# A change to a kernel

A Trainium2 kernel in raw Bass. Each change is traced through the code before it is run; then its result is given, and at the end why.

## The inputs

From the reference program:

~~~python
kernel_name = 'mk_macaron_d1_jaxref_r8_615368'
_drawn_inputs = setup_inputs
def setup_inputs(seed: int=0):
    np.random.seed(seed)
    _w = jnp.asarray
    def _L0_attn_setup():
        import jax, jax.numpy as jnp
        import numpy as np
        EPS = 1e-05
        NUM_HEADS = 16
        FEATURE_DIM = 16
        CHUNK = 64
        def _phi(x):
            f = x.shape[-1]
            return (x[..., :, None] * x[..., None, :]).reshape(*x.shape[:-1], f * f)
        key = jax.random.key(seed)
        ks = jax.random.split(key, 5)
        b, l, d = (4, 256, 128)
        h, f = (NUM_HEADS, FEATURE_DIM)
        hd = d // h
        scale = 0.02
        return {'hidden_states': jax.random.normal(ks[0], (b, l, d), jnp.float32), 'Wq': jax.random.normal(ks[1], (d, h * f), jnp.float32) * scale, 'Wk': jax.random.normal(ks[2], (d, h * f), jnp.float32) * scale, 'Wv': jax.random.normal(ks[3], (d, h * hd), jnp.float32) * scale, 'Wo': jax.random.normal(ks[4], (h * hd, d), jnp.float32) * scale}
    _L0_attn_in = _L0_attn_setup()
    def _L0_ffn_setup():
        import jax, jax.numpy as jnp
        import numpy as np
        K = 2
        CAP_FACTOR = 1.25
        key = jax.random.key(seed)
        ks = jax.random.split(key, 6)
        B, T, C, H, E = (8, 256, 128, 512, 8)
        return {'x': jax.random.normal(ks[0], (B, T, C), dtype=jnp.float32), 'Wr': jax.random.normal(ks[1], (C, E), dtype=jnp.float32) * 0.02, 'W1': jax.random.normal(ks[2], (E, C, H), dtype=jnp.float32) * 0.02, 'b1': jax.random.normal(ks[3], (E, H), dtype=jnp.float32) * 0.02, 'W2': jax.random.normal(ks[4], (E, H, C), dtype=jnp.float32) * 0.02, 'b2': jax.random.normal(ks[5], (E, C), dtype=jnp.float32) * 0.02}
    _L0_ffn_in = _L0_ffn_setup()
    _d = {'L0_attn_hidden_states': _L0_attn_in['hidden_states'], 'L0_attn_Wq': _L0_attn_in['Wq'], 'L0_attn_Wk': _L0_attn_in['Wk'], 'L0_attn_Wv': _L0_attn_in['Wv'], 'L0_attn_Wo': _L0_attn_in['Wo'], 'L0_ffn_Wr': _L0_ffn_in['Wr'], 'L0_ffn_W1': _L0_ffn_in['W1'], 'L0_ffn_b1': _L0_ffn_in['b1'], 'L0_ffn_W2': _L0_ffn_in['W2'], 'L0_ffn_b2': _L0_ffn_in['b2']}
    _x0 = _d['L0_attn_hidden_states']
    _d['L0_attn_hidden_states'] = jax.random.normal(jax.random.fold_in(jax.random.key(seed), 1), (8, 256, 128), dtype=_x0.dtype)
    del _x0
    return _d
def setup_inputs(seed=0):
    import zlib
    import numpy as np
    out = dict(_drawn_inputs(seed))
    spreads = {}
    factors = {'L0_attn_Wq': 6.404,
     'L0_attn_Wk': 6.228,
     'L0_attn_Wv': 4.762,
     'L0_attn_Wo': 4.704,
     'L0_ffn_Wr': 4.659,
     'L0_ffn_W1': 5.232,
     'L0_ffn_b1': 8.0,
     'L0_ffn_W2': 4.298,
     'L0_ffn_b2': 8.0}
    for name, (base, spread) in spreads.items():
        noise = np.random.default_rng([zlib.crc32(name.encode()), seed]).standard_normal(out[name].shape)
        drawn = base * np.exp(spread * noise) if base else spread * noise
        out[name] = jnp.asarray(drawn.astype(out[name].dtype))
    for name, factor in factors.items():
        out[name] = (out[name] * factor).astype(out[name].dtype)
    return out
~~~

## The kernel

This version passes the check below. Parts that the changes do not touch are left out, as marked.

~~~python
import concourse.bass as bass
from concourse import mybir
from contextlib import ExitStack
P = 128
B, T, C = 8, 256, 128
E, HID, K_TOP = 8, 512, 2
CAP = int(T / E * 1.25)
HEADS, F, HD = 16, 16, C // 16
TT = T // P
NT = B * TT
GB = 4
NG = B // GB
GT = GB * TT
SLOTS = E * CAP
KT = 3
SP_ = KT * P
GS = GB * CAP
HC = HID // P
NP = B // 2
PT = 2 * T
PTT = 2 * TT
LN_RING = 4
VW = 32
W1_RING = 7
LN_EPS = 1e-5
DEN_EPS = 1e-5
BIG = 1e30
HEAD_ORDER = [0, 2, 4, 6, 1, 3, 5, 7, 8, 10, 12, 14, 9, 11, 13, 15]
A_RING = 6
MISC = ("bt", "xt", "lg", "ps", "ot", "pw", "dph", "dpl", "yt", "cb", "qk", "v", "ox", "oT", "wo")
def weave(main, *sides):
    behind = [[] for _ in main]
    for start, every, stages in sides:
        for j, stage in enumerate(stages):
            behind[min(int(start + j * every), len(main) - 1)].append(stage)
    out = []
    for entry, extra in zip(main, behind):
        out += entry + extra
    return out
def stage_order():
    def norm(which, pair):
        return [("ln1", which, pair), ("ln2", which, pair)]
    def choose(l, g):
        return [("lg", l, g), ("c1", l, g), ("c2", l, g), ("sm", l, g), ("ps", l, g)]
    def spread(l, g):
        return [("ot", l, g, i) for i in range(GB)] + [("pw", l, g)]
    def dispatch(l, g):
        return [(kind, l, g, i) for i in range(GB) for kind in ("dph", "dpl")]
    def combine(l, g):
        yt, cb = ([(kind, l, g, i) for i in range(GB)] for kind in ("yt", "cb"))
        return [yt[0], yt[1], yt[2], cb[0], yt[3], cb[1], cb[2], cb[3]]
    def heads(p):
        return [("qk", p, w, c) for w in range(2) for c in range(2)]
    def experts(l, g):
        main = [[("up", l, g, 0)]]
        for e in range(E):
            if e + 1 < E:
                main.append([("up", l, g, e + 1)])
            main.append([("down", l, g, e)])
        return main
    order = [("bt",)]
    order += [("ln1", 0, 0), ("ln1", 0, 1), ("ln2", 0, 0), ("xt", 0, 0), ("ln2", 0, 1), ("xt", 0, 1)]
    order += choose(0, 0) + spread(0, 0) + [("ln1", 0, 2), ("ln1", 0, 3)] + dispatch(0, 0)
    order += weave(experts(0, 0), (0, 1, [("ln2", 0, 2), ("ln2", 0, 3)]), (2, 1, [("xt", 0, 2), ("xt", 0, 3)]),
                   (4, 1, choose(0, 1)), (10, .7, spread(0, 1)), (13, .4, dispatch(0, 1)))
    order += weave(experts(0, 1), (0, .8, combine(0, 0)), (6, 1, norm(1, 0)), (7, 1, [("xt", 1, 0)]), (8, 1, heads(0)),
                   (8, 1, norm(1, 1)), (12, 1, [("ld", 0), ("v", 0), ("v", 1), ("xt", 1, 1)]))
    main = []
    for n in range(B * HEADS // 2):
        main.append([("sc",) + divmod(n, HEADS // 2)])
        if n >= 3 and n % 2:
            b, q = divmod((n - 3) // 2, HEADS // 4)
            main[-1] += [("av", b, q)] + ([("xe", b, q // 2)] if q % 2 else [])
    sides = [(0, 1, [("ld", 1)]), (0, 1, heads(1)), (4, 1, [("v", 2), ("v", 3)]), (0, 1, combine(0, 1)),
             (6, 1, norm(1, 2)), (9, 1, [("xt", 1, 2)]), (10, 2, heads(2)), (10, 1, norm(1, 3)),
             (20, 1, [("xt", 1, 3)]), (22, 2, heads(3))]
    for b in range(B):
        if b >= 2:
            sides.append((8 * (b - 1) - 1, 1, [("ld", b)]))
        if b >= 4:
            sides.append((8 * (b - 3) + 2, 1, [("v", b)]))
        if b < B - 1:
            sides.append((8 * (b + 1) + 3, 2, [("ox", b), ("oT", b), ("wo", b)]))
    sides += [(25, 1, norm(2, 0)), (28, 1, [("xt", 2, 0)]), (40, 1, norm(2, 1)), (43, 1, [("xt", 2, 1)]),
              (44, 1, choose(1, 0)), (49, 1, spread(1, 0)), (55, 1, dispatch(1, 0)), (56, 1, norm(2, 2))]
    order += weave(main, *sides)
    order += [("av", B - 1, HEADS // 4 - 1), ("xe", B - 1, 1)]
    order += weave(experts(1, 0), (0, 1, [("ox", B - 1), ("oT", B - 1), ("wo", B - 1)]), (1, 1, [("xt", 2, 2)]),
                   (2, 1, norm(2, 3)), (5, 1, [("xt", 2, 3)]), (6, 1, choose(1, 1)), (11, .5, spread(1, 1)),
                   (13, .4, dispatch(1, 1)))
    order += weave(experts(1, 1), (0, .8, combine(1, 0)))
    order += combine(1, 1)
    return order
def macaron_program(nc, x_in, wq_in, wk_in, wv_in, wo_in, wr_in, w1_in, b1_in, w2_in, b2_in, out):
    f32, f16, i32 = mybir.dt.float32, mybir.dt.float16, mybir.dt.int32
    ALU, ACT, AX = mybir.AluOpType, mybir.ActivationFunctionType, mybir.AxisListType
    ORDER = stage_order()
    nth, seen, count_of = {}, {}, {}
    item = {}
    for s in ORDER:
        nth[s] = seen.get(s[0], 0)
# ... lines 102 to 105 left out
    def before(stage, kind):
        return count_of[stage].get(kind, 0)
    ctx = ExitStack()
    with ctx:
        def sb(name, shape, dt=f32):
            return ctx.enter_context(nc.sbuf_tensor(name, shape, dt))
        def sem(name):
            return ctx.enter_context(nc.semaphore(name))
# ... lines 114 to 123 left out
        lg = sb("lg", [P, GT, E])
# ... lines 125 to 136 left out
        oh = sb("oh", [P, GT, SP_], f16)
# ... lines 138 to 140 left out
        xe = sb("xe", [P, 2, 2, E, GS], f16)
# ... lines 142 to 149 left out
        wsm = sb("wsm", [P, 2, 8 + 3 * 256 - 128], f16)
        wo = sb("wo", [P, C])
        qk16 = sb("qk16", [P, 2, 2, 2, PT], f16)
        stack = sb("stack", [P, 2, 2, HEADS, T], f16)
        amat = sb("amat", [P, A_RING, 2, T + P])
        wsml = amat[:, 0, :, :].rearrange("p h c -> p (h c)")[:, 0:648]
# ... lines 156 to 166 left out
        ones16 = sb("ones16", [P, P], f16)
# ... lines 168 to 172 left out
        psS = ctx.enter_context(nc.psum_tensor("psS", [P, 4, 512], f32))
        psY = ctx.enter_context(nc.psum_tensor("psY", [P, 2, 512], f32))
        psM = ctx.enter_context(nc.psum_tensor("psM", [P, 2, 512], f32))
        scr = nc.dram_tensor("qk_parts", [NP, 2, 2, HEADS * F, PT], f16, kind="Internal").ap()
        x_loaded = [sem(f"x_loaded{c}") for c in range(4)]
        wr_loaded, wqkv_loaded = sem("wr_loaded"), sem("wqkv_loaded")
        bias_loaded = sem("bias_loaded")
        w1_loaded = [sem(f"w1_loaded{c}") for c in range(E)]
        w2_loaded = [sem(f"w2_loaded{c}") for c in range(E)]
        wo_loaded = sem("wo_loaded")
        eps_made, consts_made = sem("eps_made"), sem("consts_made")
        zeros_made = sem("zeros_made")
        wsm_hi, wsm_split = sem("wsm_hi"), sem("wsm_split")
        w1_hi, w1_split = sem("w1_hi"), sem("w1_split")
        bank_ready = [sem(f"bank_ready{c}") for c in range(2)]
        bank_taken = [sem(f"bank_taken{c}") for c in range(2)]
        var_ready, std_ready, x_split = sem("var_ready"), sem("std_ready"), sem("x_split")
        diff_ready, exp_ready = sem("diff_ready"), sem("exp_ready")
        sel_ready, prob_split, oh_ready = sem("sel_ready"), sem("prob_split"), sem("oh_ready")
        h_ready, h_taken = sem("h_ready"), sem("h_taken")
# ... lines 193 to 196 left out
        stack_loaded = [sem(f"stack_loaded{c}") for c in range(2)]
# ... lines 198 to 201 left out
        def wait_ready(eng, stage):
            k = item[stage]
            eng.wait_ge(bank_ready[k % 2], k // 2 + 1)
        def wait_taken(eng, stage):
            k = item[stage]
            eng.wait_ge(bank_taken[k % 2], k // 2 + 1)
        def bank(stage):
            return psM[:, item[stage] % 2, :]
        def bank16(stage):
            return bank(stage).bitcast(f16)
        def taken(stage):
            return bank_taken[item[stage] % 2]
        def token_parts(which, p):
            if which == 1:
                return xa[:, :, :, :], xTa[:, :, :, :]
            q = slice(PTT * (p % 2), PTT * (p % 2 + 1))
            return xf[:, p // 2, :, q, :], xTf[:, :, q, :]
        def parity(l, g):
            return (l * NG + g) % 2
        WR, WQ, WV = slice(0, 8), (8, 264), 520
        block = ctx.enter_context(nc.Block())
        @block.sync
        def _(sp):
            for c in range(4):
                sp.dma_start(x[:, 4 * c:4 * c + 4, :],
                             x_in[2 * c:2 * c + 2].rearrange("b (t p) c -> p (b t) c", p=P)).then_inc(x_loaded[c], 16)
                if c == 0:
                    sp.dma_start(wsml[:, WR], wr_in).then_inc(wr_loaded, 16)
                    sp.dma_start(bias_rows[0:E * HC, :], b1_in.rearrange("e (h c) -> (e h) c", c=P)).then_inc(bias_loaded, 16)
                    sp.dma_start(bias_rows[E * HC:, :], b2_in).then_inc(bias_loaded, 16)
            sp.dma_start(wsml[:, 8:264], wq_in).then_inc(wqkv_loaded, 16)
            sp.dma_start(wsml[:, 264:520], wk_in).then_inc(wqkv_loaded, 16)
            sp.dma_start(wsml[:, 520:648], wv_in).then_inc(wqkv_loaded, 16)
            sp.dma_start(wo[:, :], wo_in).then_inc(wo_loaded, 16)
            for e in range(E):
                if e >= W1_RING:
                    sp.wait_ge(w1_split, e - W1_RING + 1)
                sp.dma_start(w1s[:, e % W1_RING, :], w1_in[e]).then_inc(w1_loaded[e], 16)
                sp.dma_start(w2[:, e, :, :], w2_in[e].rearrange("(h p) c -> p h c", p=P)).then_inc(w2_loaded[e], 16)
            n_stored = 0
            for s in ORDER:
                if s[0] == "qk":
                    _, p, w, c = s
                    wait_taken(sp, s)
                    sp.dma_start(scr[p, w, :, c * P:(c + 1) * P, :].rearrange("a r t -> r a t"),
                                 qk16[:, w, c, :, :]).then_inc(qk_stored[2 * w + c], 16)
                elif s[0] == "ld":
                    b = s[1]
                    p = b // 2
                    for c in range(4):
                        sp.wait_ge(qk_stored[c], 16 * (p + 1))
                    if b >= 2:
                        sp.wait_ge(s_ready, (b - 1) * HEADS // 2)
                    for w in range(2):
                        for r in range(4):
                            part = (r % 2) if w == 0 else (r // 2)
                            src = scr[p, w, part, :, (b % 2) * T:(b % 2 + 1) * T].rearrange("(h f) t -> f h t", f=F)
                            sp.dma_start(stack[r * F:(r + 1) * F, b % 2, w, :, :], src).then_inc(stack_loaded[b % 2], 16)
                elif s[0] == "cb" and s[1] == 1:
                    _, _, g, i = s
                    wait_taken(sp, s)
                    b = g * GB + i
                    sp.dma_start(out[b].rearrange("(t p) c -> p t c", p=P),
                                 x[:, TT * b:TT * b + TT, :]).then_inc(stored, 16)
                    n_stored += 1
            sp.wait_ge(stored, 16 * n_stored)
        @block.gpsimd
        def _(pool):
            steps = [0]
            def link(ins):
                steps[0] += 1
                ins.then_inc(pool_step, 1)
                pool.wait_ge(pool_step, steps[0])
            pool.memset(eps[:, :], LN_EPS).then_inc(eps_made, 1)
            pool.memset(ident16[:, :], 0.0)
            pool.memset(ones16[:, :], 1.0)
            pool.iota(iota_i[:, :], pattern=[[1, CAP]], base=1, channel_multiplier=0)
            pool.iota(rank_i[:, :, :], pattern=[[0, GT], [-1, E]], base=E, channel_multiplier=0)
            link(pool.memset(ident[:, :], 0.0))
            pool.affine_select(out=ident16[:, :], in_=ident16[:, :], pattern=[[-1, P]], compare_op=ALU.not_equal,
                               fill=1.0, base=0, channel_multiplier=1)
            pool.affine_select(out=ident[:, :], in_=ident[:, :], pattern=[[-1, P]], compare_op=ALU.not_equal,
                               fill=1.0, base=0, channel_multiplier=1)
            pool.affine_select(out=upper16[:, :], in_=ones16[:, :], pattern=[[1, P]], compare_op=ALU.is_gt,
                               fill=0.0, base=0, channel_multiplier=-1)
            pool.tensor_copy(iota[:, :], iota_i[:, :])
            pool.tensor_copy(rank[:, :, :], rank_i[:, :, :]).then_inc(consts_made, 1)
            pool.memset(oh[:, :, SLOTS:], 0.0)
            pm = pmask[:, :].rearrange("p (b k a e) -> p b k a e", b=GB, k=KT, a=2)
            link(pool.memset(pmask[:, :], 1.0))
            link(pool.affine_select(out=pm, in_=pm, pattern=[[0, GB], [P, KT], [0, 2], [-CAP, E]],
                                    compare_op=ALU.is_ge, fill=0.0, base=0, channel_multiplier=1))
            last = pool.affine_select(out=pm, in_=pm, pattern=[[0, GB], [-P, KT], [0, 2], [CAP, E]],
                                      compare_op=ALU.is_gt, fill=0.0, base=CAP, channel_multiplier=-1)
            last.then_inc(consts_made, 1)
            def split_small(n, cols):
                pool.wait_ge(wsm_hi, n)
                pool.tensor_tensor(wsm[:, 1, cols], wsml[:, cols], wsm[:, 0, cols], ALU.subtract).then_inc(wsm_split, 1)
            split_small(1, WR)
            for e in range(E):
                pool.wait_ge(w1_hi, e + 1)
                pool.tensor_tensor(w1[:, 1, e, :], w1s[:, e % W1_RING, :], w1[:, 0, e, :], ALU.subtract).then_inc(w1_split, 1)
            pool.memset(yT[:, :, :, SLOTS:], 0.0).then_inc(zeros_made, 1)
            split_small(2, slice(8, 648))
            pool.wait_ge(wsm_split, 2)
            link(pool.memset(stack[4 * F:, :, :, :, :], 0.0))
            link(pool.memset(vst[:, :, :, :, :], 0.0))
            pool.memset(vst[:, :, :, :, 2 * HD:2 * HD + 1], 1.0)
            pool.memset(vst[:, :, :, :, VW + 2 * HD + 1:VW + 2 * HD + 2], 1.0).then_inc(zeros_made, 1)
            for s in ORDER:
                if s[0] == "sc":
                    n = nth[s]
                    pool.wait_ge(s_taken, n + 1)
                    d = amat[:, n % A_RING, :, 0:2 * P].rearrange("p h (c t) -> p h c t", t=P)
                    pool.affine_select(out=d, in_=d, pattern=[[0, 2], [0, 2], [1, P]], compare_op=ALU.is_ge,
                                       fill=0.0, base=0, channel_multiplier=-1).then_inc(a_ready, 1)
        @block.scalar
        def _(act):
            act.wait_ge(eps_made, 1)
            act.activation(warm[:, :], eps[:, :], ACT.Sqrt)
            act.wait_ge(wr_loaded, 16)
            act.activation(wsm[:, 0, WR], wsml[:, WR], ACT.Copy).then_inc(wsm_hi, 1)
            def split_w1(e):
                act.wait_ge(w1_loaded[e], 16)
                act.activation(w1[:, 0, e, :], w1s[:, e % W1_RING, :], ACT.Copy).then_inc(w1_hi, 1)
            n_w1 = 0
            for s in ORDER:
                kind = s[0]
                n = nth[s]
                if kind == "ln1":
                    act.wait_ge(var_ready, n + 1)
                    act.activation(std[:, n % LN_RING, :], meanvar[:, n % LN_RING, :, 1], ACT.Sqrt,
                                   bias=eps[:, :]).then_inc(std_ready, 1)
                elif kind == "c1":
                    act.wait_ge(diff_ready, n + 1)
                    act.activation(lexp[:, :, :], ldiff[:, :, :], ACT.Exp).then_inc(exp_ready, 1)
                elif kind == "up":
                    _, l, g, e = s
                    if n >= 2:
                        act.wait_ge(y_ready, n - 1)
                    if n == 0:
                        wait_taken(act, ("bt",))
                    for c in range(HC):
                        if c % 2 == 0:
                            act.wait_ge(h_ready, 2 * n + c // 2 + 1)
                        ins = act.activation(hid[:, n % 2, c, :], psS[:, 2 * (n % 2) + c // 2, (c % 2) * GS:(c % 2 + 1) * GS],
                                             ACT.Relu, bias=biasT[:, e * HC + c:e * HC + c + 1])
                    ins.then_inc(h_taken, 1)
                elif kind == "down":
                    _, l, g, e = s
                    if n == 0:
                        act.wait_ge(zeros_made, 1)
                    act.wait_ge(y_ready, n + 1)
                    act.activation(yT[:, parity(l, g), :, e * CAP:(e + 1) * CAP],
                                   psY[:, n % 2, 0:GS].rearrange("p (b c) -> p b c", b=GB), ACT.Identity,
                                   bias=biasT[:, E * HC + e:E * HC + e + 1]).then_inc(y_taken, 1)
                elif kind == "yt":
                    i = s[3]
                    wait_taken(act, s)
                    act.activation(y16[:, 0, i, :], yp[:, n % 2, :], ACT.Copy).then_inc(yh_ready, 1)
                elif kind == "qk":
                    _, p, w, c = s
                    wait_ready(act, s)
                    if p:
                        act.wait_ge(qk_stored[2 * w + c], 16 * p)
                    act.activation(qk16[:, w, c, 0, :], bank(s), ACT.Copy, scale=F ** -0.5 if w == 0 else 1.0)\
                        .then_inc(qk_hi, 1)
                elif kind == "sc":
                    act.wait_ge(s_ready, n + 1)
                    if n >= A_RING:
                        act.wait_ge(av_done, (n - A_RING) // 2 + 1)
                    act.activation(amat[:, n % A_RING, :, :], psS[:, 2 * (n % 2):2 * (n % 2) + 2, 0:T + P], ACT.Square)\
                        .then_inc(s_taken, 1)
                elif kind == "oT":
                    wait_ready(act, s)
                    act.activation(oT[:, :], bank(s)[:, 0:T], ACT.Copy).then_inc(taken(s), 1)
                if s in (("ln1", 0, 1), ("c1", 0, 0), ("c2", 0, 0), ("sm", 0, 0), ("dph", 0, 0, 0)):
                    for _ in range(1 if s[0] == "ln1" else 2 if s[0] in ("c1", "c2") else 1):
                        split_w1(n_w1)
                        n_w1 += 1
                elif s == ("dph", 0, 0, 2):
                    split_w1(n_w1)
                    n_w1 += 1
                    act.wait_ge(wqkv_loaded, 48)
                    act.activation(wsm[:, 0, 8:648], wsml[:, 8:648], ACT.Copy).then_inc(wsm_hi, 1)
            assert n_w1 == E
        @block.vector
        def _(dve):
            steps = [0]
            def link(ins):
                steps[0] += 1
                ins.then_inc(dve_step, 1)
                dve.wait_ge(dve_step, steps[0])
            def over_experts(t):
                return t[:, :].unsqueeze(2).broadcast_to([P, GT, E])
            dve.wait_ge(consts_made, 1)
            for s in ORDER:
                kind = s[0]
                n = nth[s]
                if kind == "bt":
                    wait_ready(dve, s)
                    dve.tensor_copy(biasT[:, :], bank(s)[:, 0:E * HC + E]).then_inc(taken(s), 1)
                elif kind == "ln1":
                    _, which, p = s
                    if which == 0:
                        dve.wait_ge(x_loaded[p], 16)
                    else:
                        for b in (2 * p, 2 * p + 1):
                            wait_taken(dve, ("cb", 0, b // GB, b % GB) if which == 1 else ("wo", b))
                    for i in range(PTT):
                        ins = dve.bn_stats(stats[:, n % LN_RING, i, :], x[:, PTT * p + i, :])
# ... lines 413 to 461 left out
                elif kind == "sm":
# ... lines 463 to 467 left out
                    link(dve.tensor_copy(p16[:, :, 0, :], prob[:, :, :]))
                    dve.tensor_tensor(p16[:, :, 1, :], prob[:, :, :], p16[:, :, 0, :], ALU.subtract).then_inc(prob_split, 1)
                elif kind == "ps":
                    wait_ready(dve, s)
                    dve.scalar_tensor_tensor(out=key[:, :, :, :].rearrange("p a b e -> p (a b e)"),
                                             in0=bank(s)[:, 0:GT * E], scalar=1.0,
                                             in1=sel[:, :, :, :].rearrange("p a b e -> p (a b e)"),
                                             op0=ALU.add, op1=ALU.mult).then_inc(taken(s), 1)
                    wait_taken(dve, s)
                    for i in range(GB):
                        dve.tensor_tensor(
                            oh[:, TT * i:TT * i + TT, 0:SLOTS].rearrange("p a (e c) -> p a e c", e=E),
                            iota[:, :].unsqueeze(1).unsqueeze(1).broadcast_to([P, TT, E, CAP]),
                            key[:, :, i, :].unsqueeze(3).broadcast_to([P, TT, E, CAP]),
                            ALU.is_equal).then_inc(oh_ready, 1)
                elif kind == "pw":
                    _, l, g = s
                    if n == 0:
                        dve.wait_ge(consts_made, 2)
                    wait_ready(dve, s)
                    pm = yp[:, 0, 0:GB * KT * 2 * E]
                    if before(s, "yt"):
                        dve.wait_ge(yl_ready, before(s, "yt"))
                    dve.tensor_tensor(pm, bank(s)[:, 0:GB * KT * 2 * E], pmask[:, :], ALU.mult).then_inc(taken(s), 1)
                    wait_taken(dve, s)
                    link(dve.tensor_reduce(pslot[:, parity(l, g), :], pm.rearrange("p (s a) -> p s a", a=2 * E), AX.X, ALU.add))
                elif kind == "ot":
                    _, l, g, i = s
                    wait_ready(dve, s)
                    dve.tensor_copy(ohT[:, parity(l, g), i, :, :].rearrange("p k t -> p (k t)"),
                                    bank16(s)[:, 0:KT * T]).then_inc(taken(s), 1)
                elif kind in ("dph", "dpl"):
                    _, l, g, i = s
                    wait_ready(dve, s)
                    dve.tensor_copy(xe[:, parity(l, g), int(kind == "dpl"), :, i * CAP:(i + 1) * CAP],
                                    bank(s)[:, 0:SLOTS].rearrange("p (e c) -> p e c", e=E)).then_inc(taken(s), 1)
                elif kind == "yt":
                    _, l, g, i = s
                    wait_ready(dve, s)
                    if n >= 2:
                        dve.wait_ge(yl_ready, n - 1)
                    u = parity(l, g)
                    dve.tensor_tensor(yp[:, n % 2, :].rearrange("p (k c) -> p k c", k=KT),
                                      bank(s)[:, 0:SP_].rearrange("p (k c) -> p k c", k=KT),
                                      pslot[:, u, KT * i:KT * i + KT].unsqueeze(2).broadcast_to([P, KT, C]),
                                      ALU.mult).then_inc(taken(s), 1)
                    dve.wait_ge(yh_ready, n + 1)
                    dve.tensor_tensor(y16[:, 1, i, :], yp[:, n % 2, :], y16[:, 0, i, :], ALU.subtract).then_inc(yl_ready, 1)
                elif kind == "cb":
                    _, l, g, i = s
                    t = g * GT + TT * i
                    wait_ready(dve, s)
                    xt = x[:, t:t + TT, :].rearrange("p t c -> p (t c)")
                    dve.tensor_tensor(xt, bank(s)[:, 0:T], xt, ALU.add).then_inc(taken(s), 1)
                elif kind == "qk":
                    _, p, w, c = s
                    dve.wait_ge(qk_hi, n + 1)
                    dve.scalar_tensor_tensor(out=qk16[:, w, c, 1, :], in0=bank(s), scalar=F ** -0.5 if w == 0 else 1.0,
                                             in1=qk16[:, w, c, 0, :], op0=ALU.mult, op1=ALU.subtract).then_inc(taken(s), 1)
                elif kind == "v":
                    b = s[1]
# ... lines 529 to 532 left out
                    for a in range(2):
                        c0 = a * (VW + HD)
                        ins = dve.tensor_copy(vst[:, b % 4, :, :, c0:c0 + HD], v[:, :, :, a, :])
                    ins.then_inc(taken(s), 1)
                elif kind == "xe":
                    _, b, half = s
                    dve.wait_ge(av_done, 4 * b + 2 * half + 2)
                    dve.tensor_copy(xy[:, b % 2, half, :], psY[:, half, 0:T]).then_inc(xy_taken, 1)
                elif kind == "ox":
# ... lines 542 to 545 left out
                    dve.tensor_tensor(onorm[:, :, :].rearrange("p t (g a d) -> p (t g) a d", a=2, d=HD),
                                      r[:, :, 0:2 * HD].rearrange("p g (a d) -> p g a d", a=2),
                                      rden[:, :, :].unsqueeze(3).broadcast_to([P, 16, 2, HD]), ALU.mult).then_inc(taken(s), 1)
                elif kind == "wo":
                    b = s[1]
                    wait_ready(dve, s)
                    xt = x[:, TT * b:TT * b + TT, :].rearrange("p t c -> p (t c)")
                    dve.tensor_tensor(xt, bank(s)[:, 0:T], xt, ALU.add).then_inc(taken(s), 1)
        @block.tensor
        def _(pe):
            mm = pe.matmul
            def take_bank(stage):
                k = item[stage]
                if k >= 2:
                    pe.wait_ge(bank_taken[k % 2], k // 2)
            def three(dst, lhs, rhs):
                mm(dst, lhs(0), rhs(0), start=True, stop=False)
                mm(dst, lhs(0), rhs(1), start=False, stop=False)
                return mm(dst, lhs(1), rhs(0), start=False, stop=True)
            pe.wait_ge(consts_made, 1)
            for s in ORDER:
                kind = s[0]
                n = nth[s]
                if kind in MISC:
                    take_bank(s)
                    m = bank(s)
                last = None
                if kind == "bt":
                    pe.wait_ge(bias_loaded, 32)
                    nb = E * HC + E
                    last = pe.transpose(m[:, 0:nb], bias_rows[:, :], ident[0:nb, 0:nb])
                elif kind == "xt":
                    pe.wait_ge(x_split, nth[("ln2",) + s[1:]] + 1)
                    src = token_parts(*s[1:])[0]
                    m16 = bank16(s)
# ... lines 581 to 584 left out
                elif kind == "lg":
                    _, l, g = s
                    wait_taken(pe, ("xt", 2 * l, 2 * g))
                    wait_taken(pe, ("xt", 2 * l, 2 * g + 1))
                    if n == 0:
                        pe.wait_ge(wsm_split, 1)
                    for t in range(GT):
                        for a in range(2):
                            last = mm(m[:, t * 2 * E:(t + 1) * 2 * E], xTf[:, a, t, :], wsm[:, :, WR],
                                      start=(a == 0), stop=(a == 1))
                elif kind == "ps":
                    pe.wait_ge(sel_ready, n + 1)
                    w = GB * E
                    mm(m[:, 0:w], upper16[:, :], sel[:, 0, :, :], start=True, stop=True)
                    mm(m[:, w:2 * w], ones16[:, :], sel[:, 0, :, :], start=True, stop=False)
                    last = mm(m[:, w:2 * w], upper16[:, :], sel[:, 1, :, :], start=False, stop=True)
                elif kind == "ot":
                    i = s[3]
                    pe.wait_ge(oh_ready, n + 1)
                    m16 = bank16(s)
                    for k in range(KT):
                        for t in range(TT):
                            o = (k * TT + t) * P
                            last = pe.transpose(m16[:, o:o + P], oh[:, TT * i + t, k * P:(k + 1) * P], ident16[:, :])
                elif kind == "pw":
                    pe.wait_ge(prob_split, n + 1)
                    for i in range(GB):
                        for k in range(KT):
                            o = (i * KT + k) * 2 * E
                            for t in range(TT):
                                last = mm(m[:, o:o + 2 * E], oh[:, TT * i + t, k * P:(k + 1) * P],
                                          p16[:, TT * i + t, :, :], start=(t == 0), stop=(t == TT - 1))
                elif kind in ("dph", "dpl"):
                    i = s[3]
                    for t in range(TT):
                        last = mm(m[:, 0:SLOTS], xf[:, parity(*s[1:3]), int(kind == "dpl"), TT * i + t, :], oh[:, TT * i + t, 0:SLOTS],
                                  start=(t == 0), stop=(t == TT - 1))
                elif kind == "up":
                    _, l, g, e = s
                    u = parity(l, g)
                    if e == 0:
                        for i in range(GB):
                            wait_taken(pe, ("dph", l, g, i))
                            wait_taken(pe, ("dpl", l, g, i))
                    if n < E:
                        pe.wait_ge(w1_split, e + 1)
# ... lines 631 to 639 left out
                elif kind == "down":
# ... lines 641 to 646 left out
                    if before(s, "xe"):
                        pe.wait_ge(xy_taken, before(s, "xe"))
                    for c in range(HC):
                        ins = mm(psY[:, n % 2, 0:GS], w2[:, e, c, :], hid[:, n % 2, c, :], start=(c == 0), stop=(c == HC - 1))
                    ins.then_inc(y_ready, 1)
                elif kind == "yt":
                    _, l, g, i = s
                    pe.wait_ge(y_taken, nth[("down", l, g, E - 1)] + 1)
                    for k in range(KT):
                        last = pe.transpose(m[:, k * P:(k + 1) * P], yT[:, parity(l, g), i, k * P:(k + 1) * P], ident[:, :])
                elif kind == "cb":
                    _, l, g, i = s
                    pe.wait_ge(yl_ready, nth[("yt", l, g, i)] + 1)
                    for t in range(TT):
                        for k in range(KT):
# ... lines 662 to 664 left out
                elif kind == "qk":
                    _, p, w, c = s
                    wait_taken(pe, ("xt", 1, p))
                    if n == 0:
                        pe.wait_ge(wsm_split, 2)
                    o = WQ[w] + c * P
                    last = three(m, lambda a: wsm[:, a, o:o + P],
                                 lambda a: xTa[:, a, :, :].rearrange("p t c -> p (t c)"))
                elif kind == "v":
                    for t in range(TT):
                        last = three(m[:, t * P:(t + 1) * P], lambda a: xTa[:, a, TT * (s[1] % 2) + t, :], lambda a: wsm[:, a, WV:WV + C])
                elif kind == "sc":
                    _, b, pair = s
                    if pair == 0:
                        pe.wait_ge(stack_loaded[b % 2], 8 * 16 * (b // 2 + 1))
                        if b == 0:
                            pe.wait_ge(zeros_made, 2)
                    if n >= 2:
                        pe.wait_ge(s_taken, n - 1)
                    else:
                        pe.wait_ge(h_taken, before(s, "up"))
                    for j in range(2):
                        h = HEAD_ORDER[2 * pair + j]
                        d = psS[:, 2 * (n % 2) + j, :]
# ... lines 689 to 733 left out
INPUTS = ["L0_attn_hidden_states", "L0_attn_Wq", "L0_attn_Wk", "L0_attn_Wv", "L0_attn_Wo",
          "L0_ffn_Wr", "L0_ffn_W1", "L0_ffn_b1", "L0_ffn_W2", "L0_ffn_b2"]
def kernel(**inputs):
# ... lines 737 to 741 left out
    for name in INPUTS:
        a = np.ascontiguousarray(inputs[name])
        arrays[f"in_{name}"] = a
        args.append(nc.dram_tensor(f"in_{name}", a.shape, mybir.dt.from_np(a.dtype), kind="ExternalInput").ap())
    args.append(nc.dram_tensor("out", (B, T, C), mybir.dt.float32, kind="ExternalOutput").ap())
# ... lines 747 to 749 left out
~~~

## The check

Each version is built for the chip and then run in the instruction-level simulator with its race detector on. The run must end, and the outputs must be finite and agree with the reference within bounds. A version can fail by a data race, a semaphore race, a deadlock, NaN or inf, wrong values, a read of memory that it has not written, or a refusal by the build. The simulator fills memory that was never written with NaN and refuses most reads of bytes that still belong to an earlier tile. The race detector takes semaphore waits and drains, with what follows from them, as order. Queue order serves between TensorE's matmuls and transposes, except in the row-tile case below; on another engine it does not order a compute instruction's write after an earlier compute instruction's read, whatever the distance. It also counts as data races, when nothing orders them, two engines on one PSUM bank and 32-partition quadrant, reads included; two matmuls from different row tiles of one tiling mode into one bank and quadrant; and two Pool instructions in which different Q7 cores both read or both write the same 16 partitions, the cores being counted from each operand's start partition. A wait on an engine's compute instruction covers its earlier compute instructions. Most reads of SBUF or PSUM bytes last written under another tensor's name are refused, padding included.

## Change 1, to the kernel above

~~~diff
--- before.py
+++ after.py
@@ -22,6 +22,7 @@
 LN_RING = 4
 VW = 32
 W1_RING = 7
+WARM_UP = 64
 LN_EPS = 1e-5
 DEN_EPS = 1e-5
 BIG = 1e30
@@ -41,9 +42,9 @@
     def norm(which, pair):
         return [("ln1", which, pair), ("ln2", which, pair)]
     def choose(l, g):
-        return [("lg", l, g), ("c1", l, g), ("c2", l, g), ("sm", l, g), ("ps", l, g)]
+        return [("lg", l, g), ("c1", l, g), ("c2", l, g), ("ps", l, g)]
     def spread(l, g):
-        return [("ot", l, g, i) for i in range(GB)] + [("pw", l, g)]
+        return [("sm", l, g), ("pw", l, g)] + [("ot", l, g, i) for i in range(GB)]
     def dispatch(l, g):
         return [(kind, l, g, i) for i in range(GB) for kind in ("dph", "dpl")]
     def combine(l, g):
@@ -58,13 +59,12 @@
                 main.append([("up", l, g, e + 1)])
             main.append([("down", l, g, e)])
         return main
-    order = [("bt",)]
-    order += [("ln1", 0, 0), ("ln1", 0, 1), ("ln2", 0, 0), ("xt", 0, 0), ("ln2", 0, 1), ("xt", 0, 1)]
-    order += choose(0, 0) + spread(0, 0) + [("ln1", 0, 2), ("ln1", 0, 3)] + dispatch(0, 0)
-    order += weave(experts(0, 0), (0, 1, [("ln2", 0, 2), ("ln2", 0, 3)]), (2, 1, [("xt", 0, 2), ("xt", 0, 3)]),
-                   (4, 1, choose(0, 1)), (10, .7, spread(0, 1)), (13, .4, dispatch(0, 1)))
-    order += weave(experts(0, 1), (0, .8, combine(0, 0)), (6, 1, norm(1, 0)), (7, 1, [("xt", 1, 0)]), (8, 1, heads(0)),
-                   (8, 1, norm(1, 1)), (12, 1, [("ld", 0), ("v", 0), ("v", 1), ("xt", 1, 1)]))
+    order = [("bt",), ("ln1", 0, 0), ("ln1", 0, 1), ("ln2", 0, 0), ("xt", 0, 0), ("ln2", 0, 1), ("xt", 0, 1)]
+    order += choose(0, 0) + dispatch(0, 0)
+    order += weave(experts(0, 0), (0, .5, spread(0, 0)), (2, 1, norm(0, 2)), (4, 1, norm(0, 3)),
+                   (4, 2, [("xt", 0, 2), ("xt", 0, 3)]), (7, 1, choose(0, 1)), (11.5, .5, dispatch(0, 1)))
+    order += weave(experts(0, 1), (0, .5, spread(0, 1)), (1, .8, combine(0, 0)), (6, 1, norm(1, 0)), (9, 1, [("xt", 1, 0)]),
+                   (10, 1, heads(0)), (10, 1, norm(1, 1)), (14, 1, [("ld", 0), ("v", 0), ("v", 1), ("xt", 1, 1)]))
     main = []
     for n in range(B * HEADS // 2):
         main.append([("sc",) + divmod(n, HEADS // 2)])
@@ -82,13 +82,13 @@
         if b < B - 1:
             sides.append((8 * (b + 1) + 3, 2, [("ox", b), ("oT", b), ("wo", b)]))
     sides += [(25, 1, norm(2, 0)), (28, 1, [("xt", 2, 0)]), (40, 1, norm(2, 1)), (43, 1, [("xt", 2, 1)]),
-              (44, 1, choose(1, 0)), (49, 1, spread(1, 0)), (55, 1, dispatch(1, 0)), (56, 1, norm(2, 2))]
+              (44, 1, choose(1, 0)), (49, 1, dispatch(1, 0)), (57, 1, spread(1, 0)), (57, 1, norm(2, 2))]
     order += weave(main, *sides)
     order += [("av", B - 1, HEADS // 4 - 1), ("xe", B - 1, 1)]
     order += weave(experts(1, 0), (0, 1, [("ox", B - 1), ("oT", B - 1), ("wo", B - 1)]), (1, 1, [("xt", 2, 2)]),
-                   (2, 1, norm(2, 3)), (5, 1, [("xt", 2, 3)]), (6, 1, choose(1, 1)), (11, .5, spread(1, 1)),
-                   (13, .4, dispatch(1, 1)))
-    order += weave(experts(1, 1), (0, .8, combine(1, 0)))
+                   (2, 1, norm(2, 3)), (5, 1, [("xt", 2, 3)]), (7, 1, choose(1, 1)),
+                   (11.5, .5, dispatch(1, 1)))
+    order += weave(experts(1, 1), (0, .5, spread(1, 1)), (2, .8, combine(1, 0)))
     order += combine(1, 1)
     return order
 def macaron_program(nc, x_in, wq_in, wk_in, wv_in, wo_in, wr_in, w1_in, b1_in, w2_in, b2_in, out):
@@ -180,7 +180,7 @@
         w1_loaded = [sem(f"w1_loaded{c}") for c in range(E)]
         w2_loaded = [sem(f"w2_loaded{c}") for c in range(E)]
         wo_loaded = sem("wo_loaded")
-        eps_made, consts_made = sem("eps_made"), sem("consts_made")
+        eps_made, ones_made, consts_made = sem("eps_made"), sem("ones_made"), sem("consts_made")
         zeros_made = sem("zeros_made")
         wsm_hi, wsm_split = sem("wsm_hi"), sem("wsm_split")
         w1_hi, w1_split = sem("w1_hi"), sem("w1_split")
@@ -252,11 +252,9 @@
                         sp.wait_ge(qk_stored[c], 16 * (p + 1))
                     if b >= 2:
                         sp.wait_ge(s_ready, (b - 1) * HEADS // 2)
-                    for w in range(2):
-                        for r in range(4):
-                            part = (r % 2) if w == 0 else (r // 2)
-                            src = scr[p, w, part, :, (b % 2) * T:(b % 2 + 1) * T].rearrange("(h f) t -> f h t", f=F)
-                            sp.dma_start(stack[r * F:(r + 1) * F, b % 2, w, :, :], src).then_inc(stack_loaded[b % 2], 16)
+                    for w, r, part, np_ in ((0, 0, 0, 2), (0, 2, 0, 2), (1, 0, 0, 2), (1, 2, 1, 1), (1, 3, 0, 1)):
+                        src = scr[p, w, part:part + np_, :, (b % 2) * T:(b % 2 + 1) * T].rearrange("a (f h) t -> (a f) h t", f=F)
+                        sp.dma_start(stack[r * F:(r + np_) * F, b % 2, w, :, :], src).then_inc(stack_loaded[b % 2], 16)
                 elif s[0] == "cb" and s[1] == 1:
                     _, _, g, i = s
                     wait_taken(sp, s)
@@ -274,7 +272,7 @@
                 pool.wait_ge(pool_step, steps[0])
             pool.memset(eps[:, :], LN_EPS).then_inc(eps_made, 1)
             pool.memset(ident16[:, :], 0.0)
-            pool.memset(ones16[:, :], 1.0)
+            pool.memset(ones16[:, :], 1.0).then_inc(ones_made, 1)
             pool.iota(iota_i[:, :], pattern=[[1, CAP]], base=1, channel_multiplier=0)
             pool.iota(rank_i[:, :, :], pattern=[[0, GT], [-1, E]], base=E, channel_multiplier=0)
             link(pool.memset(ident[:, :], 0.0))
@@ -294,15 +292,19 @@
             last = pool.affine_select(out=pm, in_=pm, pattern=[[0, GB], [-P, KT], [0, 2], [CAP, E]],
                                       compare_op=ALU.is_gt, fill=0.0, base=CAP, channel_multiplier=-1)
             last.then_inc(consts_made, 1)
-            def split_small(n, cols):
-                pool.wait_ge(wsm_hi, n)
-                pool.tensor_tensor(wsm[:, 1, cols], wsml[:, cols], wsm[:, 0, cols], ALU.subtract).then_inc(wsm_split, 1)
-            split_small(1, WR)
+            pool.wait_ge(wsm_hi, 1)
+            pool.tensor_tensor(wsm[:, 1, WR], wsml[:, WR], wsm[:, 0, WR], ALU.subtract).then_inc(wsm_split, 1)
             for e in range(E):
                 pool.wait_ge(w1_hi, e + 1)
                 pool.tensor_tensor(w1[:, 1, e, :], w1s[:, e % W1_RING, :], w1[:, 0, e, :], ALU.subtract).then_inc(w1_split, 1)
             pool.memset(yT[:, :, :, SLOTS:], 0.0).then_inc(zeros_made, 1)
-            split_small(2, slice(8, 648))
+            pool.wait_ge(wsm_hi, 2)
+            for w in range(2):
+                o = WQ[w]
+                pool.tensor_tensor(wsm[:, 1, o:o + 256].rearrange("p (f h) -> p f h", h=HEADS),
+                                   wsml[:, o:o + 256].rearrange("p (h f) -> p f h", f=F),
+                                   wsm[:, 0, o:o + 256].rearrange("p (f h) -> p f h", h=HEADS), ALU.subtract)
+            pool.tensor_tensor(wsm[:, 1, WV:], wsml[:, WV:], wsm[:, 0, WV:], ALU.subtract).then_inc(wsm_split, 1)
             pool.wait_ge(wsm_split, 2)
             link(pool.memset(stack[4 * F:, :, :, :, :], 0.0))
             link(pool.memset(vst[:, :, :, :, :], 0.0))
@@ -335,6 +337,11 @@
                 elif kind == "c1":
                     act.wait_ge(diff_ready, n + 1)
                     act.activation(lexp[:, :, :], ldiff[:, :, :], ACT.Exp).then_inc(exp_ready, 1)
+                elif kind == "dph" and n < GB:
+                    _, l, g, i = s
+                    wait_ready(act, s)
+                    act.activation(xe[:, parity(l, g), 0, :, i * CAP:(i + 1) * CAP],
+                                   bank(s)[:, 0:SLOTS].rearrange("p (e c) -> p e c", e=E), ACT.Copy).then_inc(taken(s), 1)
                 elif kind == "up":
                     _, l, g, e = s
                     if n >= 2:
@@ -375,15 +382,19 @@
                 elif kind == "oT":
                     wait_ready(act, s)
                     act.activation(oT[:, :], bank(s)[:, 0:T], ACT.Copy).then_inc(taken(s), 1)
-                if s in (("ln1", 0, 1), ("c1", 0, 0), ("c2", 0, 0), ("sm", 0, 0), ("dph", 0, 0, 0)):
-                    for _ in range(1 if s[0] == "ln1" else 2 if s[0] in ("c1", "c2") else 1):
-                        split_w1(n_w1)
-                        n_w1 += 1
-                elif s == ("dph", 0, 0, 2):
+                for _ in range({("ln1", 0, 1): 1, ("c1", 0, 0): 2, ("ps", 0, 0): 3, ("dph", 0, 0, 0): 1}.get(s, 0)):
                     split_w1(n_w1)
                     n_w1 += 1
+                if s == ("dph", 0, 0, 3):
+                    split_w1(n_w1)
+                    n_w1 += 1
+                elif s == ("up", 0, 0, 0):
                     act.wait_ge(wqkv_loaded, 48)
-                    act.activation(wsm[:, 0, 8:648], wsml[:, 8:648], ACT.Copy).then_inc(wsm_hi, 1)
+                    for w in range(2):
+                        o = WQ[w]
+                        act.activation(wsm[:, 0, o:o + 256].rearrange("p (f h) -> p f h", h=HEADS),
+                                       wsml[:, o:o + 256].rearrange("p (h f) -> p f h", f=F), ACT.Copy)
+                    act.activation(wsm[:, 0, WV:], wsml[:, WV:], ACT.Copy).then_inc(wsm_hi, 1)
             assert n_w1 == E
         @block.vector
         def _(dve):
@@ -496,7 +507,7 @@
                     wait_ready(dve, s)
                     dve.tensor_copy(ohT[:, parity(l, g), i, :, :].rearrange("p k t -> p (k t)"),
                                     bank16(s)[:, 0:KT * T]).then_inc(taken(s), 1)
-                elif kind in ("dph", "dpl"):
+                elif kind in ("dph", "dpl") and not (kind == "dph" and n < GB):
                     _, l, g, i = s
                     wait_ready(dve, s)
                     dve.tensor_copy(xe[:, parity(l, g), int(kind == "dpl"), :, i * CAP:(i + 1) * CAP],
@@ -562,6 +573,9 @@
                 mm(dst, lhs(0), rhs(0), start=True, stop=False)
                 mm(dst, lhs(0), rhs(1), start=False, stop=False)
                 return mm(dst, lhs(1), rhs(0), start=False, stop=True)
+            pe.wait_ge(ones_made, 1)
+            for _ in range(WARM_UP):
+                mm(psS[:, 0, 0:P], ones16[:, :], ones16[:, :], start=True, stop=True)
             pe.wait_ge(consts_made, 1)
             for s in ORDER:
                 kind = s[0]
@@ -600,7 +614,6 @@
                     last = mm(m[:, w:2 * w], upper16[:, :], sel[:, 1, :, :], start=False, stop=True)
                 elif kind == "ot":
                     i = s[3]
-                    pe.wait_ge(oh_ready, n + 1)
                     m16 = bank16(s)
                     for k in range(KT):
                         for t in range(TT):
@@ -608,6 +621,8 @@
                             last = pe.transpose(m16[:, o:o + P], oh[:, TT * i + t, k * P:(k + 1) * P], ident16[:, :])
                 elif kind == "pw":
                     pe.wait_ge(prob_split, n + 1)
+                    if n == 0:
+                        pe.wait_ge(consts_made, 2)
                     for i in range(GB):
                         for k in range(KT):
                             o = (i * KT + k) * 2 * E
@@ -616,6 +631,8 @@
                                           p16[:, TT * i + t, :, :], start=(t == 0), stop=(t == TT - 1))
                 elif kind in ("dph", "dpl"):
                     i = s[3]
+                    if kind == "dph":
+                        pe.wait_ge(oh_ready, nth[("ps",) + s[1:3]] * GB + i + 1)
                     for t in range(TT):
                         last = mm(m[:, 0:SLOTS], xf[:, parity(*s[1:3]), int(kind == "dpl"), TT * i + t, :], oh[:, TT * i + t, 0:SLOTS],
                                   start=(t == 0), stop=(t == TT - 1))
@@ -676,7 +693,7 @@
                 elif kind == "sc":
                     _, b, pair = s
                     if pair == 0:
-                        pe.wait_ge(stack_loaded[b % 2], 8 * 16 * (b // 2 + 1))
+                        pe.wait_ge(stack_loaded[b % 2], 5 * 16 * (b // 2 + 1))
                         if b == 0:
                             pe.wait_ge(zeros_made, 2)
                     if n >= 2:
~~~

### Trace

**Step 1, inventory in diff order.**
- `WARM_UP = 64` is added.
- `choose` loses `sm`. `spread` becomes sm, pw, ot×4 and moves behind `dispatch` in every group. The weave offsets change.
- Semaphore `ones_made` is added.
- `ld`: eight DMAs become five, with source pattern `(f h)` instead of `(h f)`.
- Pool: `ones16` raises `ones_made`. Pool: the q, k and v split becomes three `tensor_tensor`s, with permuted columns for q and k.
- ACT: evacuates the first four `dph`, follows a new `split_w1` schedule, and writes the permuted `wsm[:,0]` at `("up",0,0,0)`.
- DVE: skips those four `dph`.
- PE: 64 warm-up matmuls into `psS[:, 0, 0:P]`. The `oh_ready` wait moves from `ot` to `dph`; `pw` gains `consts_made >= 2`; `sc` waits for 5·16 instead of 8·16.

**Step 2, warm-up.** Does each operand exist? `ones16` is set on Pool and raises `ones_made`; PE waits for 1 first. The output is 128 fp32 columns, within one bank. The next users of psS bank 0 are `up` matmuls on the same engine, and the PSUM page says TensorE writes land in issue order. ACT reads psS only after `h_ready`, an increment on a later matmul. Pool also reads `ones16`, and two reads are harmless. Closed.

**Step 3, weave positions.** `experts` gives 16 entries, index 0..15.
- (0,0): sm 0, pw 0, ot 1,1,2,2. norm(0,2) 2,3; norm(0,3) 4,5; xt(0,2) 4, xt(0,3) 6. lg 7, c1 8, c2 9, ps 10. Dispatch(0,1) takes 11,12,12,13,13,14,14,15.
- (0,1): sm 0, pw 0, ot 1,1,2,2. yt0, yt1 at 1, yt2 2, cb0 3, yt3 4, cb1 and cb2 5, cb3 6. ln1(1,0) comes at 6 behind cb3, and its waits on cb0 and cb1 point backwards. xt(1,0) 9, heads 10..13, ld 14, v and xt(1,1) 15.
- Attention: lg 44, c1 45, c2 46, ps 47, dispatch 49..56, sm 57, pw 58, ot 59..62, below the cap of 63. ln1(2,2) at 57 needs wo 4 and 5; wo(5) sits at 8·6+3+4 = 55.
- (1,0): xt(2,2) 1, ln1(2,3) 2 behind wo(7), xt(2,3) 5, lg 7, ps 10, dispatch 11..15. (1,1): spread 0..2, combine(1,0) from 2.

Every printed wait that was checked names an earlier stage, so one common order gives no cycle among them.

**Step 4, `oh`, single buffer.** `dph` waits for `nth[ps]*GB + i + 1`: 1..4 for the first group, 5..8 for (0,1), 13..16 for (1,1). `s[1:3]` is (l,g), as the key needs. Each `dpl` follows its `dph`, and pw and ot follow all four. Who guards their columns 320..383? Pool's `oh[:, :, SLOTS:]` memset precedes the second `consts_made`, and PE waits for 2 in the first `pw`, ahead of the first `ot`. `dph` reads only `0:SLOTS`. Does ps(0,1) overwrite `oh` too soon? Its DVE code does `wait_ready` on a PE matmul issued after pw, ot and dispatch of (0,0), and that completion covers the earlier reads.

**Step 5, `sm` behind `ps`.** Lines 463 to 467 of `sm` are left out, as is c2. From the printed part it writes `p16` and raises `prob_split`. `sel` and `lexp` are next altered by c1 and c2 of the next group, which lie behind `sm` (8 against 0; 45 against 0 of the weave before). ACT's `lexp` overwrite waits on `diff_ready`, a later DVE increment covering `sm`. The DVE page warns that DRAIN does not protect same-engine read-after-write. Here `sel` and `sm` are separated by ps, whose readiness goes through PE's `sel_ready` wait. `p16` is overwritten only after DVE's `wait_ready` of the previous pw. `key` is rewritten in ps(0,1), behind PE waits on `oh_ready` 4.

**Step 6, pw before ot.** `pm` borrows `yp[:, 0]`. `before(s,"yt")` is 0 for pw(0,0) and pw(0,1), and 8 for pw(1,0); it is 8 for pw(1,1) as well, since combine(1,0) begins at index 2. The reduce is linked before a yt writes `yp`. `pslot` and `ohT` go by parity; their old readers, yt and cb of layer 0, are complete through `yl_ready` and the PE readiness. Closed.

**Step 7, two engines evacuating.** `dph` i on ACT and `dpl` i on DVE are neighbouring items, hence different psM banks. Can `bank_taken` be met by the wrong increment? Item k+2 is written only after `take_bank` saw item k taken, so increments on one semaphore are a chain regardless of engine. ACT writes `xe[..., 0, ...]` and DVE `xe[..., 1, ...]`, disjoint bytes. PE's `up` waits for all eight. ACT may read PSUM and writes f16 to SBUF, a legal direction. For n ≥ 4 DVE writes, and its `wait_ready` stands behind the earlier `up` reads.

**Step 8, `split_w1`.** Counts 1+2+3+1+1 = 8 = E. The last needs `w1_loaded[7]`, which SP issues after `w1_split >= 1`; Pool supplies that from `w1_hi` 1 and `wsm_hi` 1, both already raised. No loop.

**Step 9, permuted weights.** Column o+16f+h of `wsm` takes `wsml` column o+16h+f, for both halves and both w; `WQ` = (8, 264), 256 wide, and `WV:` covers 520..647 = 128. `wsm_hi` 2 is on ACT's last of three, covering its earlier two; `wsm_split` 2 likewise on Pool. `wsml` lies in amat slot 0: the first overwrite by `sc` needs `s_ready`, behind PE's `zeros_made >= 2`, raised by Pool after `wait_ge(wsm_split, 2)`. The stack memset at partition 64 shifts Q7 cores against the split; that same wait is kept between them.

**Step 10, the five loads.** Scratch rows are now f·16+h. Merging `(a f)` needs a-stride = 16·f-stride: 256·512 = 131072 and 16·(16·512) = 131072, equal. Query bands hold parts 0,1,0,1; key bands 0,1,1,0. Products: hi·hi, lo·lo, hi·lo, lo·hi, the same four as before in another order. Destinations cover rows 0..63 for each w, partition in dim 0. Heads remain in dim h, so `HEAD_ORDER` is unaffected. Increments: 5·16 = 80 per batch; for b=6 the wait is 320 = 4·80. Only the full sum meets it, since the `s_ready` wait keeps the b+2 loads behind the b matmuls.

**Step 11, forecast.** No fault was found in the printed lines. The riskiest new access is PE reading `oh` in `pw` and `ot` without a local `oh_ready` wait; `pe.wait_ge(oh_ready, nth[("ps",) + s[1:3]] * GB + i + 1)` in the preceding `dph` closes it, and `consts_made` 2 closes the padding. The residual doubt is the hidden body of `sm` and `ln2`. A pass is expected.

Verdict before the run: it passes the check (chance of passing: 84 in 100).

### Result

The version passed the check.

## Why change 1 passed

A near version read memory that it had not written, or went out of bounds:

~~~text
RuntimeError: Attempt to read data for sbuf tensor oh (id: 29) accessed memory that's uninitialized
~~~

From that version to this one:

~~~diff
--- before.py
+++ after.py
@@ -615,5 +615,4 @@
                 elif kind == "ot":
                     i = s[3]
-                    pe.wait_ge(oh_ready, n + 1)
                     m16 = bank16(s)
                     for k in range(KT):
@@ -623,4 +622,6 @@
                 elif kind == "pw":
                     pe.wait_ge(prob_split, n + 1)
+                    if n == 0:
+                        pe.wait_ge(consts_made, 2)
                     for i in range(GB):
                         for k in range(KT):
@@ -631,4 +632,6 @@
                 elif kind in ("dph", "dpl"):
                     i = s[3]
+                    if kind == "dph":
+                        pe.wait_ge(oh_ready, nth[("ps",) + s[1:3]] * GB + i + 1)
                     for t in range(TT):
                         last = mm(m[:, 0:SLOTS], xf[:, parity(*s[1:3]), int(kind == "dpl"), TT * i + t, :], oh[:, TT * i + t, 0:SLOTS],
~~~

The change puts `dispatch` ahead of `spread`, so `dph` becomes the first TensorE reader of `oh`; formerly `ot` was, and its `oh_ready` wait also covered the later `pw`, `dph` and `dpl` in queue order. Now `pe.wait_ge(oh_ready, nth[("ps",) + s[1:3]] * GB + i + 1)` holds each `dph` until DVE has written that batch item's one-hot. Each `dpl` follows its own `dph` on the same queue, and `pw` and `ot` follow after all four waits (1 to 4 in group (0, 0)).

The near version kept the wait in `ot` and had none in `dph`. The bank counts do not replace it: counting `MISC` stages, the first `dph` is item 5, and `take_bank` asks only that item 3, `lg`, be taken. DVE writes `oh` after evacuating `ps`, item 4. So `dph` could read never-written bytes, which matches the message naming `oh`; it does not name the reader, and `dph(0, 0, 0)` is likely.

The rule comes from the check and its message: bytes must be written, with a wait between the engines, before a matmul reads them. The padding `oh[:, :, SLOTS:]` is also covered by the first `lg`: its `wsm_split` wait of 1 is met by a Pool instruction issued after that memset, and a wait covers earlier ones.

On a chip. No chip run of this version is shown, and a pass in the simulator leaves that open.

The trace in hindsight. The forecast was right. Step 4 decided it, placing the `oh_ready` wait in `dph` with counts 1..4, 5..8 and 13..16 and `pw` and `ot` behind; step 11 named the same line as the guard. The recount agrees for the weave positions, 1+2+3+1+1 = 8 splits, stride 131072, and 5·16 = 80 rising to 320. Step 4 left out that the first `lg`'s wait on `wsm_split` already covers the padding. Step 5 rested on left-out lines of `sm` and `c2`; the pass settles that doubt, and the one about `ln2`, for the checker only.

To carry over. When a reorder makes another stage the first reader of a buffer on an engine, check that the cross-engine ready wait moves to that stage with the right count. A PSUM bank handshake two items back does not stand in for it where the evacuation it counts comes before the write.
